# A change to a kernel

A Trainium2 kernel in raw Bass. Each change is traced through the code before it is run; then its result is given, and at the end why.

## The kernel

This version passes the check below. Parts that the changes do not touch are left out, as marked.

~~~python
import numpy as np
import concourse.bass as bass
from concourse import mybir
from contextlib import ExitStack
def preln_attention_ffn(nc: bass.Bass, x_d, wqkv_d, bqkv_d, wout_d, bout_d, relk_d, relv_d, relvc_d, alphas_d,
                        wffn_d, bffn_d, lorab_d, out_d):
    f32, bf16 = mybir.dt.float32, mybir.dt.bfloat16
    ALU, ACT = mybir.AluOpType, mybir.ActivationFunctionType
    AX = mybir.AxisListType
    B, N, DIM = x_d.shape
    P = 128
    VOCAB, DH = relv_d.shape
    MAXREL = (VOCAB - 1) // 2
    NP = wqkv_d.shape[1] // (3 * P)
# ... lines 15 to 17 left out
    SCALE = DH ** -0.5
    E_ = 8
    R_ = lorab_d.shape[0] // E_
    SCALING = 16 / R_
    EPS = 1e-5
    T = N // P
    TILES = B * T
    PAIRS = B * NP
    HEADS = 2 * PAIRS
    LOW = -3.0e38
    STEEP = 2.0 ** 64
# ... lines 29 to 34 left out
    FFN = DIM + E_ + R_
# ... lines 36 to 39 left out
    with ctx:
        def sb(name, shape, dt=f32):
            return ctx.enter_context(nc.sbuf_tensor(name, shape, dt))
        def sem(name):
            return ctx.enter_context(nc.semaphore(name))
        ident = sb("ident", [P, P])
# ... lines 46 to 56 left out
        rcol = sb("rcol", [P, NP, T])
# ... lines 58 to 62 left out
        wffn = sb("wffn", [P, FFN])
        bffn = sb("bffn", [P, FFN])
        lorab = sb("lorab", [P, DIM])
        x_sb = sb("x_sb", [P, TILES, DIM])
        stats = sb("stats", [P, TILES, 6])
        mv = sb("mv", [P, TILES, 2])
        std = sb("std", [P, TILES])
        rstd = sb("rstd", [P, TILES])
# ... lines 71 to 74 left out
        v_sb = [sb(f"v_sb{i}", [P, T, P]) for i in range(2)]
# ... lines 76 to 85 left out
        a_sb = [sb(f"a_sb{i}", [P, T, N]) for i in range(3)]
        aT = [sb(f"aT{i}", [P, 2, T, N]) for i in range(4)]
        clip = [sb(f"clip{i}", [P, 2, T, MAXREL]) for i in range(2)]
        diag = [sb(f"diag{i}", [P, 2, T, P]) for i in range(2)]
        diagT = [sb(f"diagT{i}", [P, 2, T, P]) for i in range(2)]
        r1T = [sb(f"r1T{i}", [P, N]) for i in range(3)]
        r2T = [sb(f"r2T{i}", [P, N]) for i in range(2)]
        r3T = [sb(f"r3T{i}", [P, N]) for i in range(2)]
# ... lines 94 to 99 stand in the diff
        ginv = sb("ginv", [P, TILES])
        gbf = sb("gbf", [P, TILES, E_], bf16)
        z_sb = sb("z_sb", [P, TILES, E_, R_])
        zT = sb("zT", [P, B, P])
        def pb(name):
            return ctx.enter_context(nc.psum_tensor(name, [P, 512], f32))
        ps_qk, ps_p0, ps_p1, ps_s0, ps_s1, ps_a, ps_d, ps_y = (
# ... lines 107 to 114 stand in the diff
        made, scratch_zero = sem("made"), sem("scratch_zero")
        relk_done, cols_done, relv_done = sem("relk_done"), sem("cols_done"), sem("relv_done")
        alpha_exp, alpha_done, wk_done, xb_done = sem("alpha_exp"), sem("alpha_done"), sem("wk_done"), sem("xb_done")
        dve_p, row_stats, var_done, std_done = sem("dve_p"), sem("row_stats"), sem("var_done"), sem("std_done")
        xn_done, xnT_ready, xnT_saved = sem("xn_done"), sem("xnT_ready"), sem("xnT_saved")
        qk_ready, qk_saved, q0_ready = sem("qk_ready"), sem("qk_saved"), sem("q0_ready")
        p_ready, band_saved, band_filled = sem("p_ready"), sem("band_saved"), sem("band_filled")
        band_out = [sem(f"band_out{i}") for i in range(4)]
        skew_in = [sem(f"skew_in{i}") for i in range(4)]
        s_ready, s_saved, s_added = sem("s_ready"), sem("s_saved"), sem("s_added")
        top_step, nmax_done = sem("top_step"), sem("nmax_done")
        limit_done, ramp_done, pen_added = sem("limit_done"), sem("ramp_done"), sem("pen_added")
        exp_done, rinv_done, normed = sem("exp_done"), sem("rinv_done"), sem("normed")
        diag_out = [sem(f"diag_out{i}") for i in range(DRING)]
        diag_in = [sem(f"diag_in{i}") for i in range(DRING)]
        t_ready, t_saved = sem("t_ready"), sem("t_saved")
        g_ready, g_saved, clipped = sem("g_ready"), sem("g_saved"), sem("clipped")
        v_ready, v_saved = sem("v_ready"), sem("v_saved")
        r1_ready, r2_ready, r3_ready = sem("r1_ready"), sem("r2_ready"), sem("r3_ready")
        r1_saved, r2_saved, r3_saved = sem("r1_saved"), sem("r2_saved"), sem("r3_saved")
        rows_ready, rows_saved = sem("rows_ready"), sem("rows_saved")
        proj_done, y_done, y_stats = sem("proj_done"), sem("y_done"), sem("y_stats")
        std2_done, yn_done, ynT_ready, ynT_saved = sem("std2_done"), sem("yn_done"), sem("ynT_ready"), sem("ynT_saved")
        f_ready, f_saved = sem("f_ready"), sem("f_saved")
# ... lines 139 to 145 stand in the diff
            return 0 <= p < PAIRS
        def past(p):
            return min(p + 1, PAIRS)
        def reach(eng, semaphore, value):
            if value > 0:
                eng.wait_ge(semaphore, value)
        def ring(eng, semaphores, i):
# ... lines 153 to 159 stand in the diff
            for g in range(GROUPS):
                sp.dma_start(x_sb[:, 4 * g:4 * g + 4, :], x_d[2 * g:2 * g + 2].rearrange("b (t p) d -> p (b t) d", p=P)
                             ).then_inc(x_in[g], 16)
                if g == 0:
                    sp.dma_start(wqkv[:, 0:2, :], wqkv_d[:, 0:2 * 3 * P].rearrange("p (h c) -> p h c", h=2)).then_inc(w_in, 16)
            sp.dma_start(wqkv[:, 2:NP, :], wqkv_d[:, 2 * 3 * P:].rearrange("p (h c) -> p h c", h=NP - 2)).then_inc(w_in2, 16)
            sp.wait_ge(made, MADE)
            for i in range(2):
                dst = bass.AP(band_d[i].tensor, DYN, [[2 * ROW, P], [ROW, 2], [1, P]])
                sp.dma_start(dst, zeros[:, 0:2 * P].rearrange("p (h c) -> p h c", h=2)).then_inc(scratch_zero, 16)
# ... lines 170 to 201 left out
            def slot(q):
# ... lines 203 to 212 left out
                if on(q + 2):
                    p = q + 2
                    for h in range(2):
                        sp.wait_ge(band_filled, p + 1)
                        ring(sp, skew_in, 2 * p + h - 4)
                        dst = bass.AP(band_d[p % 2].tensor, h * ROW, [[2 * ROW, P], [DYN + P, T], [1, DYN]])
                        sp.dma_start(dst, band[p % 2][:, h, :].rearrange("p (t c) -> p t c", t=T)
# ... lines 220 to 222 left out
                    fetch_diagonals(2 * q - 1)
            for q in SLOTS:
                slot(q)
                if q == -1:
# ... lines 227 to 237 stand in the diff
            nc.gpsimd.memset(zeros[:], 0.0).then_inc(made, 1)
            pool.wait_ge(made, 2)
            nc.gpsimd.affine_select(out=ident[:], in_=ones[:], compare_op=ALU.is_equal, fill=0.0, base=0,
                                    pattern=[[-1, P]], channel_multiplier=1).then_inc(made, 1)
            for h in range(2):
                nc.gpsimd.affine_select(out=mask[:, h, 0, :], in_=ones[:, 0:MAXREL], compare_op=ALU.is_ge, fill=0.0,
                                        base=-1, pattern=[[1, MAXREL]], channel_multiplier=-1).then_inc(made, 1)
                nc.gpsimd.affine_select(out=mask[:, h, 1, :], in_=ones[:, 0:MAXREL], compare_op=ALU.is_ge, fill=0.0,
                                        base=-1 - MAXREL, pattern=[[-1, MAXREL]], channel_multiplier=1).then_inc(made, 1)
# ... lines 247 to 252 stand in the diff
                pool.wait_ge(s_saved, g + 1)
                near = bass.AP(s_sb[g % 4][:].tensor, 0, [[T * N, P], [N + MAXREL, T], [1, WIN]])
                nc.gpsimd.tensor_tensor(near, near, skew[p % 2][:, g % 2, :, :], ALU.add).then_inc(s_added, 1)
            def negative_max(g):
                pool.wait_ge(top_step, 14 * g + 2)
                reach(pool, exp_done, T * (g - 1))
                nc.gpsimd.tensor_scalar(nmax[g % 2][:], top8[g % 2][:, :, 0], -1.0, 1.0, ALU.mult,
                                        ALU.mult).then_inc(nmax_done, 1)
            def scale_limit(g):
                pool.wait_ge(top_step, 14 * (g + 1))
                reach(pool, ramp_done, T * (g - 1))
                nc.gpsimd.tensor_scalar(limit[g % 2][:], top8[g % 2][:, :, TOPK - 1], STEEP, 1.0, ALU.mult,
                                        ALU.mult).then_inc(limit_done, 1)
# ... lines 266 to 270 left out
            def add_penalty(g):
                pool.wait_ge(ramp_done, T * (g + 1))
                nc.gpsimd.tensor_tensor(s_sb[g % 4][:], s_sb[g % 4][:], pen[g % 2][:], ALU.subtract).then_inc(pen_added, 1)
            def normalise(g):
                pool.wait_ge(rinv_done, g + 1)
                for t in range(T):
                    nc.gpsimd.tensor_scalar(a_sb[g % 3][:, t, :], a_sb[g % 3][:, t, :], rinv[g % 2][:, t:t + 1], 1.0,
                                            ALU.mult, ALU.mult).then_inc(normed, 1)
            def clip_block(p):
                pool.wait_ge(t_saved, 2 * p + 2)
                reach(pool, r1_ready, 2 * (p - 1))
                src = bass.AP(aT[p % 4][:].tensor, MAXREL, [[2 * T * N, P], [T * N, 2], [N + MAXREL, T], [1, MAXREL]])
                nc.gpsimd.tensor_tensor(clip[p % 2][:], src, mask[:], ALU.mult).then_inc(clipped, 1)
            def slot(q):
# ... lines 285 to 298 left out
                if on(q):
                    scale_limit(2 * q)
                    negative_max(2 * q + 1)
                    add_penalty(2 * q)
                if on(q + 1):
                    add_skew(2 * q + 2)
                if on(q):
                    normalise(2 * q)
            def scale_wout(i):
                pool.wait_ge(alpha_done, 1)
                pool.wait_ge(wout_in, 16 * 2)
                nc.gpsimd.tensor_tensor(wk[:, i, :, :], wout[:], al[:, :, i:i + 1].to_broadcast([P, NP, DIM]),
                                        ALU.mult).then_inc(wk_done, 1)
            def add_bout(g):
# ... lines 313 to 329 stand in the diff
                                        (bqkv[:], bqkv_d.rearrange("p (h c) -> p h c", h=NP), cols_in)):
                act.dma_start(dst, src).then_inc(semaphore, 16)
            act.wait_ge(var_done, 1)
            nc.scalar.activation(std[:, 0:4], mv[:, 0:4, 1], ACT.Sqrt).then_inc(std_done, 1)
            def save_xnT(g):
                act.wait_ge(xnT_ready, g + 1)
                nc.scalar.copy(xnT[:, g * 4 * P:(g + 1) * 4 * P], ps_y[:]).then_inc(xnT_saved, 1)
            def save_aT(g):
                p = g // 2
                act.wait_ge(t_ready, g + 1)
                reach(act, r3_ready, 2 * (p - 3))
                nc.scalar.copy(aT[p % 4][:, g % 2, :, :].rearrange("p c n -> p (c n)"), ps_a[:]).then_inc(t_saved, 1)
            def ramp(g):
                act.wait_ge(limit_done, g + 1)
                reach(act, pen_added, g - 1)
                for t in range(T):
                    nc.scalar.activation(pen[g % 2][:, t, :], s_sb[g % 4][:, t, :], ACT.Relu, bias=limit[g % 2][:, t:t + 1],
                                         scale=-STEEP).then_inc(ramp_done, 1)
            def exponent(g):
                act.wait_ge(pen_added, g + 1)
                act.wait_ge(nmax_done, g + 1)
                reach(act, t_ready, g - 2)
                ring(act, diag_out, g - 3)
                reach(act, rinv_done, g - 1)
                for t in range(T):
                    nc.scalar.activation(a_sb[g % 3][:, t, :], s_sb[g % 4][:, t, :], ACT.Exp, bias=nmax[g % 2][:, t:t + 1],
                                         scale=1.0, accum_out=rsum[g % 2][:, t:t + 1]).then_inc(exp_done, 1)
            def save_queries(p):
                hp = p % NP
# ... lines 359 to 363 left out
                nc.scalar.activation(q_sb[p % 3][:], ps_qk[:, 0:N], ACT.Identity, bias=bqkv[:, hp, 0:1],
                                     scale=1.0).then_inc(qk_saved, 1)
                if p == 0:
                    act.wait_ge(qk_ready, 1)
                ps_k = ps_a[:, 0:N] if p == 0 else ps_qk[:, N:2 * N]
                nc.scalar.activation(k_sb[p % 3][:], ps_k, ACT.Identity, bias=kcol[:, hp:hp + 1],
                                     scale=SCALE).then_inc(qk_saved, 1)
            def save_band(p):
                for h in range(2):
                    ring(act, band_out, 2 * p + h - 4)
                    act.wait_ge(p_ready, 2 * p + h + 1)
                    nc.scalar.copy(band[p % 2][:, h, FILL:FILL + 2 * P], ps_p[h][:, 0:2 * P]).then_inc(band_saved, 1)
            def save_scores(p):
                for h in range(2):
# ... lines 378 to 383 stand in the diff
                if on(q + 3):
                    save_queries(q + 3)
                if on(q + 2):
# ... lines 387 to 436 stand in the diff
            act.wait_ge(var_done, 2)
            nc.scalar.activation(std[:, 4:TILES], mv[:, 4:TILES, 1], ACT.Sqrt).then_inc(std_done, 1)
            for q in (-2, -1):
                save_band(q + 2)
                if on(q + 1):
                    save_scores(q + 1)
                save_queries(q + 3)
# ... lines 444 to 467 stand in the diff
            def own(ins):
                steps[0] += 1
                ins.then_inc(dve_p, 1)
                dve.wait_ge(dve_p, steps[0])
            def moments(a, e):
                for i in range(a, e):
                    if i % 4 == 0:
                        dve.wait_ge(x_in[i // 4], 16)
                    nc.vector.bn_stats(stats[:, i, :], x_sb[:, i, :]).then_inc(row_stats, 1)
                for i in range(a, e):
                    dve.wait_ge(row_stats, a + i + 1)
                    nc.vector.bn_aggr(mv[:, i, :], stats[:, i, :]).then_inc(row_stats, 1)
# ... lines 480 to 529 left out
            def add_projection(b):
                i = slice(T * b, T * (b + 1))
                dve.wait_ge(xb_done, GROUPS)
                dve.wait_ge(proj_done, NP * (b + 1))
                nc.vector.tensor_tensor(y_sb[:, i, :], ps_y[:, 0:T * DIM].rearrange("p (t c) -> p t c", t=T), y_sb[:, i, :],
                                        ALU.add).then_inc(y_done, 1)
            def row_moments(b):
                n = 2 * TILES + 2 * T * b
                dve.wait_ge(y_done, b + 1)
                for t in range(T):
                    nc.vector.bn_stats(stats[:, T * b + t, :], y_sb[:, T * b + t, :]).then_inc(row_stats, 1)
# ... lines 541 to 546 stand in the diff
                    dve.wait_ge(alpha_exp, 1)
# ... lines 548 to 597 stand in the diff
            def normal_columns(g):
                pe.wait_ge(xn_done, 4 * (g + 1))
                reach(pe, xnT_saved, g)
                for i in range(4):
                    last = transpose(ps_y[:, i * P:(i + 1) * P], xn[:, 4 * g + i, :], ident[:])
                last.then_inc(xnT_ready, 1)
            def attention_columns(g):
                pe.wait_ge(normed, T * (g + 1))
                reach(pe, t_saved, g)
                for c in range(T):
                    for t in range(T):
                        last = transpose(ps_a[:, c * N + t * P:c * N + (t + 1) * P],
                                         a_sb[g % 3][:, t, c * P:(c + 1) * P], ident[:])
                last.then_inc(t_ready, 1)
            def queries_and_keys(p):
                b, hp = divmod(p, NP)
# ... lines 614 to 626 left out
            def values(p):
                b, hp = divmod(p, NP)
                pe.wait_ge(qk_saved, 2 * past(p + 4))
                reach(pe, v_saved, p)
                for c in range(T):
                    last = mm(ps_v[:, c * P:(c + 1) * P], xnT[:, b * N + c * P:b * N + (c + 1) * P],
                              wqkv[:, hp, 2 * P:3 * P], start=True, stop=True)
                last.then_inc(v_ready, 1)
# ... lines 635 to 657 left out
            def diagonal_columns(p):
                for g in (2 * p, 2 * p + 1):
                    ring(pe, diag_in, g)
                reach(pe, rows_saved, p)
                for h in range(2):
                    for t in range(T):
                        last = transpose(ps_d[:, (h * T + t) * P:(h * T + t + 1) * P], diag[p % 2][:, h, t, :], ident[:])
                last.then_inc(g_ready, 1)
            def first_power(p):
                pe.wait_ge(v_saved, p + 1)
                pe.wait_ge(t_saved, 2 * p + 2)
                pe.wait_ge(g_saved, p + 1)
                pe.wait_ge(clipped, p + 1)
                for c in range(T):
                    for h in range(2):
                        d = slice(h * DH, (h + 1) * DH)
                        mm(ps_r1[d, 0:N], v_sb[p % 2][:, c, d], aT[p % 4][:, h, c, :], start=(c == 0), stop=False)
                for t in range(T):
                    for h in range(2):
                        d = slice(h * DH, (h + 1) * DH)
                        mm(ps_r1[d, t * P:(t + 1) * P], relv[:, t, :], diagT[p % 2][:, h, t, :], start=False, stop=False)
                for h in range(2):
                    d = slice(h * DH, (h + 1) * DH)
                    mm(ps_r1[d, MAXREL:MAXREL + P], clipv[:], clip[p % 2][:, h, :, :].rearrange("p t n -> p (t n)"),
                       start=False, stop=True).then_inc(r1_ready, 1)
            def next_power(ps, r, i, p, ready):
                for c in range(T):
                    for h in range(2):
                        d = slice(h * DH, (h + 1) * DH)
                        last = mm(ps[d, 0:N], r[:, i, c, d], aT[p % 4][:, h, c, :], start=(c == 0), stop=(c == T - 1))
                        if c == T - 1:
                            last.then_inc(ready, 1)
            def project(p):
                b, hp = divmod(p, NP)
                pe.wait_ge(wk_done, ORDER)
                pe.wait_ge(r1_saved, 2 * p + 2)
                pe.wait_ge(r2_saved, p + 1)
                if hp == 0:
                    reach(pe, y_done, b)
                for i, r in enumerate((r1T[p % 3], r2T[p % 2], r3T[p % 2])):
                    if i == 2:
                        pe.wait_ge(r3_saved, p + 1)
                    for t in range(T):
# ... lines 701 to 706 stand in the diff
                if on(q + 2):
                    relative_keys(q + 2)
                if on(q + 1):
                    scores(q + 1)
                if on(q - 1):
                    attention_columns(2 * q - 2)
# ... lines 713 to 729 stand in the diff
                    attention_columns(2 * q - 1)
# ... lines 731 to 745 stand in the diff
            for q in (-2, -1):
                relative_keys(q + 2)
                if on(q + 1):
# ... lines 749 to 795 stand in the diff
    import concourse.bacc as bacc
    from concourse.bass_utils import run_bass_kernel_spmd
    f = {k: np.asarray(v) for k, v in dict(
        x=L0_attn_x, wqkv=L0_attn_Wqkv, bqkv=L0_attn_bqkv, wout=L0_attn_Wout, bout=L0_attn_bout,
# ... lines 800 to 829 left out
~~~

## The check

Each version is built for the chip and then run in the instruction-level simulator with its race detector on. The run must end, and the outputs must be finite and agree with the reference within bounds. A version can fail by a data race, a semaphore race, a deadlock, NaN or inf, wrong values, a read of memory that it has not written, or a refusal by the build. The simulator fills memory that was never written with NaN and refuses most reads of bytes that still belong to an earlier tile.

## Change 1, to the kernel above

~~~diff
--- before.py
+++ after.py
@@ -94,6 +94,8 @@
         rows = [sb(f"rows{i}", [P, 2, T, P]) for i in range(2)]
         y_sb, yn, ynT, o_sb = x_sb, xn, xnT, xn
         ffn = sb("ffn", [P, TILES, FFN])
+        warm = sb("warm", [P, 1])
+        shift = sb("shift", [P, TILES])
         lmax = sb("lmax", [P, TILES])
         gate = sb("gate", [P, TILES, E_])
         gsum = sb("gsum", [P, TILES])
@@ -107,8 +109,10 @@
             pb(n) for n in ("ps_qk", "ps_p0", "ps_p1", "ps_s0", "ps_s1", "ps_a", "ps_d", "ps_y"))
         ps_p, ps_s = [ps_p0, ps_p1], [ps_s0, ps_s1]
         ps_v, ps_r1, ps_r2, ps_r3, ps_rows = ps_qk, ps_d, ps_p1, ps_p0, ps_d
-        ps_x, ps_f = [ps_s0, ps_s1], [ps_p0, ps_p1]
-        ps_l = [ps_qk, ps_a, ps_d, ps_y]
+        ps_x = [ps_s0, ps_s1, ps_s0, ps_s1, ps_y]
+        ps_f = [ps_s0, ps_s1, ps_s0, ps_s1, ps_s0, ps_s1, ps_s0, ps_p0]
+        ps_z = [ps_qk, ps_a, ps_d]
+        ps_l = [ps_s0, ps_s1, ps_qk, ps_a, ps_p0, ps_p1]
         x_in = [sem(f"x_in{g}") for g in range(TILES // 4)]
         relk_in, cols_in, w_in, w_in2, late_in, wout_in, ffn_in = (
             sem(n) for n in ("relk_in", "cols_in", "w_in", "w_in2", "late_in", "wout_in", "ffn_in"))
@@ -139,7 +143,7 @@
         lmax_done, gate_exp = sem("lmax_done"), sem("gate_exp")
         z_done, zT_ready, zT_saved = sem("z_done"), sem("zT_ready"), sem("zT_saved")
         l_ready, o_done = sem("l_ready"), sem("o_done")
-        by_done = sem("by_done")
+        by_done, warmed = sem("by_done"), sem("warmed")
         out_sent = sem("out_sent")
         block = ctx.enter_context(nc.Block())
         def on(p):
@@ -153,7 +157,8 @@
             if i >= 0:
                 eng.wait_ge(semaphores[i % len(semaphores)], 16 * (i // len(semaphores) + 1))
         SLOTS = range(-3, PAIRS + 4)
-        MADE = 1 + 1 + 1 + 4 + 1 + 1
+        MADE = 1 + 1 + 1 + 4 + 1 + 1 + 1
+        DONE = TILES - T
         GROUPS = TILES // 4
         @block.sync
         def _(sp):
@@ -227,11 +232,10 @@
                     load_wout()
                 if q == 2:
                     load_ffn()
-            for h in range(2):
-                sp.wait_ge(o_done, T * (h + 1))
-                sp.dma_start(out_d[h * B // 2:(h + 1) * B // 2].rearrange("b (t p) d -> p (b t) d", p=P),
-                             o_sb[:, h * TILES // 2:(h + 1) * TILES // 2, :]).then_inc(out_sent, 16)
-            sp.wait_ge(out_sent, 32)
+            for i, (a, e) in enumerate(((0, 4), (4, B - 1), (B - 1, B))):
+                sp.wait_ge(o_done, T * (i + 1))
+                sp.dma_start(out_d[a:e].rearrange("b (t p) d -> p (b t) d", p=P), o_sb[:, T * a:T * e, :]).then_inc(out_sent, 16)
+            sp.wait_ge(out_sent, 48)
         @block.gpsimd
         def _(pool):
             nc.gpsimd.memset(ones[:], 1.0).then_inc(made, 1)
@@ -247,6 +251,7 @@
             pool.wait_ge(made, 7)
             nc.gpsimd.tensor_scalar(mask[:, :, 1, :], mask[:, :, 1, :], -1.0, 1.0, ALU.mult, ALU.mult).then_inc(made, 1)
             nc.gpsimd.memset(bffn[:, DIM + E_:FFN], 0.0).then_inc(made, 1)
+            nc.gpsimd.memset(warm[:], 1.0).then_inc(made, 1)
             def add_skew(g):
                 p = g // 2
                 ring(pool, skew_in, g)
@@ -313,17 +318,42 @@
                 pool.wait_ge(xn_done, TILES)
                 nc.gpsimd.tensor_tensor(x_sb[:, 4 * g:4 * g + 4, :], x_sb[:, 4 * g:4 * g + 4, :],
                                         bout[:].unsqueeze(1).to_broadcast([P, 4, DIM]), ALU.add).then_inc(xb_done, 1)
-            for q in SLOTS:
+            def second_normal(a, e):
+                for i in range(a, e):
+                    nc.gpsimd.tensor_scalar(yn[:, i, :], y_sb[:, i, :], rstd[:, i:i + 1], shift[:, i:i + 1], ALU.mult,
+                                            ALU.add).then_inc(yn_done, 1)
+            def add_base(i, a, e):
+                pool.wait_ge(f_saved, e // T)
+                pool.wait_ge(y_done, e // T)
+                nc.gpsimd.tensor_tensor(y_sb[:, a:e, :], y_sb[:, a:e, :], ffn[:, a:e, 0:DIM], ALU.add).then_inc(by_done, 1)
+            for q in range(-3, PAIRS - 1):
                 slot(q)
                 if 1 <= q <= ORDER:
                     scale_wout(q - 1)
                 if ORDER < q <= ORDER + GROUPS:
                     add_bout(q - ORDER - 1)
-            for g in range(GROUPS):
-                pool.wait_ge(f_saved, 2 * g + 2)
-                pool.wait_ge(y_done, B)
-                nc.gpsimd.tensor_tensor(y_sb[:, 4 * g:4 * g + 4, :], y_sb[:, 4 * g:4 * g + 4, :],
-                                        ffn[:, 4 * g:4 * g + 4, 0:DIM], ALU.add).then_inc(by_done, 1)
+            q = PAIRS - 1
+            scale_limit(2 * q - 1)
+            clip_block(q - 2)
+            negative_max(2 * q)
+            add_penalty(2 * q - 1)
+            add_skew(2 * q + 1)
+            normalise(2 * q - 1)
+            scale_limit(2 * q)
+            negative_max(2 * q + 1)
+            add_penalty(2 * q)
+            pool.wait_ge(y_stats, 2)
+            second_normal(0, 4)
+            normalise(2 * q)
+            scale_limit(2 * q + 1)
+            clip_block(q - 1)
+            add_penalty(2 * q + 1)
+            second_normal(4, 8)
+            normalise(2 * q + 1)
+            second_normal(8, DONE)
+            clip_block(q)
+            for i, (a, e) in enumerate(((0, 4), (4, 8), (8, DONE), (DONE, TILES))):
+                add_base(i, a, e)
         @block.scalar
         def _(act):
             for dst, src, semaphore in ((relk[0:DH, :], relk_d, relk_in), (relk[DH:P, :], relk_d, relk_in),
@@ -378,6 +408,37 @@
                     act.wait_ge(s_ready, 2 * p + h + 1)
                     reach(act, exp_done, T * (2 * p + h - 3))
                     nc.scalar.copy(s_sb[(2 * p + h) % 4][:].rearrange("p t n -> p (t n)"), ps_s[h][:]).then_inc(s_saved, 1)
+            def save_diagonals(p):
+                act.wait_ge(g_ready, p + 1)
+                reach(act, r1_ready, 2 * (p - 1))
+                nc.scalar.copy(diagT[p % 2][:].rearrange("p h t n -> p (h t n)"), ps_d[:]).then_inc(g_saved, 1)
+            def save_values(p):
+                act.wait_ge(v_ready, p + 1)
+                reach(act, r1_ready, 2 * (p - 1))
+                nc.scalar.copy(v_sb[p % 2][:].rearrange("p t d -> p (t d)"), ps_v[:, 0:N]).then_inc(v_saved, 1)
+            def save_first(p):
+                hp = p % NP
+                act.wait_ge(r1_ready, 2 * p + 2)
+                reach(act, proj_done, p - 2)
+                for t in range(T):
+                    nc.scalar.activation(r1T[p % 3][:, t * P:(t + 1) * P], ps_r1[:, t * P:(t + 1) * P], ACT.Identity,
+                                         bias=rcol[:, hp, t:t + 1], scale=1.0).then_inc(r1_saved, 1)
+            def save_second(p):
+                act.wait_ge(r2_ready, 2 * p + 2)
+                reach(act, proj_done, p - 1)
+                nc.scalar.copy(r2T[p % 2][:], ps_r2[:, 0:N]).then_inc(r2_saved, 1)
+            def save_third(p):
+                act.wait_ge(r3_ready, 2 * p + 2)
+                reach(act, proj_done, p - 1)
+                nc.scalar.copy(r3T[p % 2][:], ps_r3[:, 0:N]).then_inc(r3_saved, 1)
+            def save_rows(q):
+                i = q - 2
+                a, e = (0 if on(q - 2) else 1), (2 if on(q - 3) else 1)
+                act.wait_ge(rows_ready, i + 1)
+                reach(act, r2_ready, 2 * (i - 1))
+                reach(act, r3_ready, 2 * (i - 2))
+                nc.scalar.copy(rows[i % 2][:, a:e, :, :].rearrange("p r t d -> p (r t d)"),
+                               ps_rows[:, a * N:e * N]).then_inc(rows_saved, 1)
             def slot(q):
                 if on(q - 1):
                     ramp(2 * q - 1)
@@ -387,50 +448,38 @@
                     save_band(q + 2)
                 if on(q - 1):
                     exponent(2 * q - 1)
-                if on(q - 1):
                     save_aT(2 * q - 2)
                 if on(q - 2):
-                    p = q - 2
-                    act.wait_ge(g_ready, p + 1)
-                    reach(act, r1_ready, 2 * (p - 1))
-                    nc.scalar.copy(diagT[p % 2][:].rearrange("p h t n -> p (h t n)"), ps_d[:]).then_inc(g_saved, 1)
+                    save_diagonals(q - 2)
                 if on(q + 1):
                     save_scores(q + 1)
                 if on(q):
                     ramp(2 * q)
                 if on(q - 3):
-                    p = q - 3
-                    act.wait_ge(r2_ready, 2 * p + 2)
-                    reach(act, proj_done, p - 1)
-                    nc.scalar.copy(r2T[p % 2][:], ps_r2[:, 0:N]).then_inc(r2_saved, 1)
+                    save_second(q - 3)
                 if on(q - 4):
-                    p = q - 4
-                    act.wait_ge(r3_ready, 2 * p + 2)
-                    reach(act, proj_done, p - 1)
-                    nc.scalar.copy(r3T[p % 2][:], ps_r3[:, 0:N]).then_inc(r3_saved, 1)
+                    save_third(q - 4)
                 if on(q - 2):
-                    p, hp = q - 2, (q - 2) % NP
-                    act.wait_ge(r1_ready, 2 * p + 2)
-                    reach(act, proj_done, p - 2)
-                    for t in range(T):
-                        nc.scalar.activation(r1T[p % 3][:, t * P:(t + 1) * P], ps_r1[:, t * P:(t + 1) * P], ACT.Identity,
-                                             bias=rcol[:, hp, t:t + 1], scale=1.0).then_inc(r1_saved, 1)
+                    save_first(q - 2)
                 if on(q):
                     exponent(2 * q)
                 if on(q - 1):
-                    p = q - 1
                     save_aT(2 * q - 1)
-                    act.wait_ge(v_ready, p + 1)
-                    reach(act, r1_ready, 2 * (p - 1))
-                    nc.scalar.copy(v_sb[p % 2][:].rearrange("p t d -> p (t d)"), ps_v[:, 0:N]).then_inc(v_saved, 1)
-                if on(q - 2) or on(q - 3):
-                    i = q - 2
-                    a, e = (0 if on(q - 2) else 1), (2 if on(q - 3) else 1)
-                    act.wait_ge(rows_ready, i + 1)
-                    reach(act, r2_ready, 2 * (i - 1))
-                    reach(act, r3_ready, 2 * (i - 2))
-                    nc.scalar.copy(rows[i % 2][:, a:e, :, :].rearrange("p r t d -> p (r t d)"),
-                                   ps_rows[:, a * N:e * N]).then_inc(rows_saved, 1)
+                    save_values(q - 1)
+                if on(q - 2):
+                    save_rows(q)
+            def root(a, e):
+                nc.scalar.activation(std[:, a:e], mv[:, a:e, 1], ACT.Sqrt).then_inc(std2_done, 1)
+            def save_ynT(g, a, e):
+                act.wait_ge(ynT_ready, g + 1)
+                nc.scalar.copy(ynT[:, a * P:e * P], ps_x[g][:, 0:(e - a) * P]).then_inc(ynT_saved, 1)
+            def gate_weights(i, a, e):
+                act.wait_ge(lmax_done, i + 1)
+                nc.scalar.activation(gate[:, a:e, :], gate[:, a:e, :], ACT.Exp).then_inc(gate_exp, 1)
+            def save_zT(i, a, e):
+                act.wait_ge(zT_ready, i + 1)
+                nc.scalar.mul(zT[:, a:e, :].rearrange("p b n -> p (b n)"), ps_z[i][:, 0:(e - a) * P],
+                              SCALING).then_inc(zT_saved, 1)
             save_xnT(0)
             act.wait_ge(cols_done, 1)
             save_queries(0)
@@ -444,24 +493,48 @@
             act.wait_ge(late_in, 16 * 8)
             nc.scalar.activation(al[:], al[:], ACT.Exp, scale=-1.0).then_inc(alpha_exp, 1)
             act.wait_ge(relv_done, 2 * T + 1)
-            for q in range(0, PAIRS + 4):
+            for q in range(0, PAIRS):
                 slot(q)
                 if 0 <= q < GROUPS - 1:
                     save_xnT(q + 1)
-            act.wait_ge(y_stats, 1)
-            nc.scalar.activation(std[:], mv[:, :, 1], ACT.Sqrt).then_inc(std2_done, 1)
-            for g in range(GROUPS):
-                act.wait_ge(ynT_ready, g + 1)
-                nc.scalar.copy(ynT[:, g * 4 * P:(g + 1) * 4 * P], ps_x[g % 2][:]).then_inc(ynT_saved, 1)
-            for h in range(2):
-                a = h * TILES // 2
-                act.wait_ge(lmax_done, h + 1)
-                nc.scalar.activation(gate[:, a:a + TILES // 2, :], gate[:, a:a + TILES // 2, :],
-                                     ACT.Exp).then_inc(gate_exp, 1)
-            for h in range(2):
-                act.wait_ge(zT_ready, h + 1)
-                nc.scalar.mul(zT[:, h * B // 2:(h + 1) * B // 2, :].rearrange("p b n -> p (b n)"), ps_x[h][:],
-                              SCALING).then_inc(zT_saved, 1)
+                if q == PAIRS - 2:
+                    act.wait_ge(y_stats, 1)
+                    root(0, DONE)
+            q = PAIRS
+            ramp(2 * q - 1)
+            save_aT(2 * q - 2)
+            save_diagonals(q - 2)
+            save_ynT(0, 0, 4)
+            save_ynT(1, 4, 8)
+            exponent(2 * q - 1)
+            save_second(q - 3)
+            save_third(q - 4)
+            save_first(q - 2)
+            save_ynT(2, 8, 12)
+            save_ynT(3, 12, DONE)
+            save_values(q - 1)
+            save_aT(2 * q - 1)
+            save_rows(q)
+            save_second(q - 2)
+            save_third(q - 3)
+            save_diagonals(q - 1)
+            save_first(q - 1)
+            save_rows(q + 1)
+            save_second(q - 1)
+            save_third(q - 2)
+            gate_weights(0, 0, DONE)
+            save_rows(q + 2)
+            nc.scalar.activation(warm[:, 0:1], warm[:, 0:1], ACT.Sqrt).then_inc(warmed, 1)
+            save_third(q - 1)
+            save_zT(0, 0, 4)
+            save_zT(1, 4, B - 1)
+            act.wait_ge(y_stats, 3)
+            root(DONE, TILES)
+            act.wait_ge(warmed, 1)
+            nc.scalar.activation(warm[:, 0:1], warm[:, 0:1], ACT.Exp).then_inc(warmed, 1)
+            save_ynT(4, DONE, TILES)
+            gate_weights(1, DONE, TILES)
+            save_zT(2, B - 1, B)
         @block.vector
         def _(dve):
             steps = [0]
@@ -541,6 +614,35 @@
                 for t in range(T):
                     dve.wait_ge(row_stats, n + t + 1)
                     nc.vector.bn_aggr(mv[:, T * b + t, :], stats[:, T * b + t, :]).then_inc(row_stats, 1)
+            def ready_variance(a, e):
+                dve.wait_ge(row_stats, 2 * TILES + 2 * e)
+                nc.vector.tensor_scalar(mv[:, a:e, 1], mv[:, a:e, 1], EPS, None, ALU.add).then_inc(y_stats, 1)
+            def add_layer_bias(b):
+                dve.wait_ge(f_ready, b + 1)
+                nc.vector.tensor_tensor(ffn[:, T * b:T * (b + 1), :],
+                                        ps_f[b][:, 0:T * FFN].rearrange("p (t c) -> p t c", t=T),
+                                        bffn[:].unsqueeze(1).to_broadcast([P, T, FFN]), ALU.add).then_inc(f_saved, 1)
+            def low_rank(i, a, e):
+                n = e - a
+                dve.wait_ge(f_saved, e // T)
+                own(nc.vector.tensor_reduce(lmax[:, a:e], ffn[:, a:e, DIM:DIM + E_], AX.X, ALU.max))
+                nc.vector.tensor_tensor(gate[:, a:e, :], ffn[:, a:e, DIM:DIM + E_],
+                                        lmax[:, a:e].unsqueeze(2).to_broadcast([P, n, E_]), ALU.subtract).then_inc(lmax_done, 1)
+                dve.wait_ge(gate_exp, i + 1)
+                own(nc.vector.tensor_reduce(gsum[:, a:e], gate[:, a:e, :], AX.X, ALU.add))
+                own(nc.vector.reciprocal(ginv[:, a:e], gsum[:, a:e]))
+                own(nc.vector.tensor_tensor(gbf[:, a:e, :], gate[:, a:e, :],
+                                            ginv[:, a:e].unsqueeze(2).to_broadcast([P, n, E_]), ALU.mult))
+                nc.vector.tensor_tensor(z_sb[:, a:e, :, :], gbf[:, a:e, :].unsqueeze(3).to_broadcast([P, n, E_, R_]),
+                                        ffn[:, a:e, DIM + E_:FFN].unsqueeze(2).to_broadcast([P, n, E_, R_]),
+                                        ALU.mult).then_inc(z_done, 1)
+            def send_rows(i, a, e):
+                dve.wait_ge(by_done, (2, 3, 4)[i])
+                for t in range(T):
+                    dve.wait_ge(l_ready, T * i + t + 1)
+                    nc.vector.tensor_tensor(o_sb[:, T * a + t:T * e:T, :],
+                                            ps_l[T * i + t][:, 0:(e - a) * DIM].rearrange("p (i d) -> p i d", d=DIM),
+                                            y_sb[:, T * a + t:T * e:T, :], ALU.add).then_inc(o_done, 1)
             for g in range(HEADS):
                 top(g)
                 if g == 0:
@@ -548,50 +650,35 @@
                     own(nc.vector.tensor_scalar(al[:], al[:], 1.0, None, ALU.add))
                     nc.vector.reciprocal(al[:], al[:]).then_inc(alpha_done, 1)
                 q = g // 2
+                if g == 2 * (PAIRS - 3):
+                    ready_variance(0, DONE)
+                if g == 2 * (PAIRS - 1) - 1:
+                    dve.wait_ge(std2_done, 1)
+                    own(nc.vector.reciprocal(rstd[:, 0:DONE], std[:, 0:DONE]))
+                    nc.vector.scalar_tensor_tensor(shift[:, 0:DONE], mv[:, 0:DONE, 0], -1.0, rstd[:, 0:DONE], ALU.mult,
+                                                   ALU.mult).then_inc(y_stats, 1)
                 if g % 2 == 0 and q >= NP + 4 and q % NP == 4:
                     add_projection(q // NP - 1)
                     row_moments(q // NP - 1)
             divide(HEADS - 1)
+            dve.wait_ge(ffn_in, 64)
+            for b in range(B - 1):
+                add_layer_bias(b)
+            low_rank(0, 0, DONE)
             add_projection(B - 1)
             row_moments(B - 1)
             dve.wait_ge(row_stats, 4 * TILES)
-            nc.vector.tensor_scalar(mv[:, :, 1], mv[:, :, 1], EPS, None, ALU.add).then_inc(y_stats, 1)
-            dve.wait_ge(std2_done, 1)
-            own(nc.vector.reciprocal(rstd[:], std[:]))
-            for i in range(TILES):
+            nc.vector.tensor_scalar(mv[:, DONE:TILES, 1], mv[:, DONE:TILES, 1], EPS, None, ALU.add).then_inc(y_stats, 1)
+            send_rows(0, 0, 4)
+            dve.wait_ge(std2_done, 2)
+            own(nc.vector.reciprocal(rstd[:, DONE:TILES], std[:, DONE:TILES]))
+            for i in range(DONE, TILES):
                 nc.vector.tensor_scalar(yn[:, i, :], y_sb[:, i, :], mv[:, i, 0:1], rstd[:, i:i + 1],
                                         ALU.subtract, ALU.mult).then_inc(yn_done, 1)
-            dve.wait_ge(ffn_in, 64)
-            for b in range(B):
-                dve.wait_ge(f_ready, b + 1)
-                nc.vector.tensor_tensor(ffn[:, T * b:T * (b + 1), :],
-                                        ps_f[b % 2][:, 0:T * FFN].rearrange("p (t c) -> p t c", t=T),
-                                        bffn[:].unsqueeze(1).to_broadcast([P, T, FFN]), ALU.add).then_inc(f_saved, 1)
-                if b % (B // 2) == B // 2 - 1:
-                    h = b // (B // 2)
-                    i = slice(h * TILES // 2, (h + 1) * TILES // 2)
-                    dve.wait_ge(f_saved, b + 1)
-                    own(nc.vector.tensor_reduce(lmax[:, i], ffn[:, i, DIM:DIM + E_], AX.X, ALU.max))
-                    nc.vector.tensor_tensor(gate[:, i, :], ffn[:, i, DIM:DIM + E_],
-                                            lmax[:, i].unsqueeze(2).to_broadcast([P, TILES // 2, E_]),
-                                            ALU.subtract).then_inc(lmax_done, 1)
-            for h in range(2):
-                i = slice(h * TILES // 2, (h + 1) * TILES // 2)
-                dve.wait_ge(gate_exp, h + 1)
-                own(nc.vector.tensor_reduce(gsum[:, i], gate[:, i, :], AX.X, ALU.add))
-                own(nc.vector.reciprocal(ginv[:, i], gsum[:, i]))
-                own(nc.vector.tensor_tensor(gbf[:, i, :], gate[:, i, :],
-                                            ginv[:, i].unsqueeze(2).to_broadcast([P, TILES // 2, E_]), ALU.mult))
-                nc.vector.tensor_tensor(z_sb[:, i, :, :], gbf[:, i, :].unsqueeze(3).to_broadcast([P, TILES // 2, E_, R_]),
-                                        ffn[:, i, DIM + E_:FFN].unsqueeze(2).to_broadcast([P, TILES // 2, E_, R_]),
-                                        ALU.mult).then_inc(z_done, 1)
-            for h in range(2):
-                dve.wait_ge(by_done, 2 * (h + 1))
-                for t in range(T):
-                    dve.wait_ge(l_ready, T * h + t + 1)
-                    a, e = h * TILES // 2 + t, (h + 1) * TILES // 2
-                    nc.vector.tensor_tensor(o_sb[:, a:e:T, :], ps_l[T * h + t][:].rearrange("p (i d) -> p i d", d=DIM),
-                                            y_sb[:, a:e:T, :], ALU.add).then_inc(o_done, 1)
+            send_rows(1, 4, B - 1)
+            add_layer_bias(B - 1)
+            low_rank(1, DONE, TILES)
+            send_rows(2, B - 1, B)
         @block.tensor
         def _(pe):
             mm, transpose = nc.tensor.matmul, nc.tensor.transpose
@@ -701,6 +788,25 @@
                         last = mm(ps_y[:, t * DIM:(t + 1) * DIM], r[:, t * P:(t + 1) * P], wk[:, i, hp, :],
                                   start=(hp == 0 and i == 0 and t == 0), stop=(hp == NP - 1 and i == ORDER - 1 and t == T - 1))
                 last.then_inc(proj_done, 1)
+            def second_power(p):
+                pe.wait_ge(rows_saved, p + 1)
+                pe.wait_ge(band_saved, 2 * past(p + 5))
+                reach(pe, r2_saved, p)
+                next_power(ps_r2, rows[p % 2], 0, p, r2_ready)
+            def third_power(p):
+                pe.wait_ge(rows_saved, p + 2)
+                pe.wait_ge(band_saved, 2 * past(p + 6))
+                reach(pe, r3_saved, p)
+                next_power(ps_r3, rows[(p + 1) % 2], 1, p, r3_ready)
+            def powers_back(q):
+                pe.wait_ge(r1_saved, 2 * past(q - 2))
+                reach(pe, r2_saved, q - 2)
+                for i, r in ((0, r1T[(q - 2) % 3]), (1, r2T[(q - 3) % 2])):
+                    if on(q - 2 - i):
+                        for t in range(T):
+                            last = transpose(ps_rows[:, (i * T + t) * P:(i * T + t + 1) * P], r[:, t * P:(t + 1) * P],
+                                             ident[:])
+                last.then_inc(rows_ready, 1)
             def slot(q):
                 if on(q + 3):
                     queries_and_keys(q + 3)
@@ -713,17 +819,9 @@
                 if on(q - 2):
                     diagonal_columns(q - 2)
                 if on(q - 3):
-                    p = q - 3
-                    pe.wait_ge(rows_saved, p + 1)
-                    pe.wait_ge(band_saved, 2 * past(p + 5))
-                    reach(pe, r2_saved, p)
-                    next_power(ps_r2, rows[p % 2], 0, p, r2_ready)
+                    second_power(q - 3)
                 if on(q - 4):
-                    p = q - 4
-                    pe.wait_ge(rows_saved, p + 2)
-                    pe.wait_ge(band_saved, 2 * past(p + 6))
-                    reach(pe, r3_saved, p)
-                    next_power(ps_r3, rows[(p + 1) % 2], 1, p, r3_ready)
+                    third_power(q - 4)
                 if on(q - 2):
                     first_power(q - 2)
                 if on(q - 1):
@@ -731,15 +829,36 @@
                     values(q - 1)
                 if on(q - 4):
                     project(q - 4)
-                if on(q - 2) or on(q - 3):
-                    pe.wait_ge(r1_saved, 2 * past(q - 2))
-                    reach(pe, r2_saved, q - 2)
-                    for i, r in ((0, r1T[(q - 2) % 3]), (1, r2T[(q - 3) % 2])):
-                        if on(q - 2 - i):
-                            for t in range(T):
-                                last = transpose(ps_rows[:, (i * T + t) * P:(i * T + t + 1) * P], r[:, t * P:(t + 1) * P],
-                                                 ident[:])
-                    last.then_inc(rows_ready, 1)
+                if on(q - 2):
+                    powers_back(q)
+            def second_columns(g, a, e):
+                pe.wait_ge(yn_done, e)
+                reach(pe, ynT_saved, g - 1)
+                for i in range(a, e):
+                    last = transpose(ps_x[g][:, (i - a) * P:(i - a + 1) * P], yn[:, i, :], ident[:])
+                last.then_inc(ynT_ready, 1)
+            def layer(b):
+                pe.wait_ge(ynT_saved, 4 if b < B - 1 else 5)
+                reach(pe, f_saved, b - 1)
+                for t in range(T):
+                    i = b * T + t
+                    last = mm(ps_f[b][:, t * FFN:(t + 1) * FFN], ynT[:, i * P:(i + 1) * P], wffn[:], start=True, stop=True)
+                last.then_inc(f_ready, 1)
+            def middle_columns(i, a, e):
+                pe.wait_ge(z_done, 1 if e < B else 2)
+                for b in range(a, e):
+                    last = transpose(ps_z[i][:, (b - a) * P:(b - a + 1) * P],
+                                     z_sb[:, T * b:T * (b + 1), :, :].rearrange("p t e r -> p (t e r)"), ident[:])
+                last.then_inc(zT_ready, 1)
+            def experts(i, a, e):
+                pe.wait_ge(zT_saved, i + 1)
+                for b in range(a, e):
+                    for t in range(T):
+                        z = slice(t * E_ * R_, (t + 1) * E_ * R_)
+                        last = mm(ps_l[T * i + t][:, (b - a) * DIM:(b - a + 1) * DIM], zT[z, b, :], lorab[z, :],
+                                  start=True, stop=True)
+                        if b == e - 1:
+                            last.then_inc(l_ready, 1)
             pe.wait_ge(made, MADE)
             normal_columns(0)
             queries_and_keys(0)
@@ -749,47 +868,52 @@
                     scores(q + 1)
                 queries_and_keys(q + 3)
             pe.wait_ge(relv_done, 2 * T + 1)
-            for q in range(0, PAIRS + 4):
+            for q in range(0, PAIRS):
                 slot(q)
                 if 0 <= q < GROUPS - 1:
                     normal_columns(q + 1)
-            def layer(b):
-                pe.wait_ge(ynT_saved, b // 2 + 1)
-                if b >= 2:
-                    pe.wait_ge(f_saved, b - 1)
-                for t in range(T):
-                    i = b * T + t
-                    last = mm(ps_f[b % 2][:, t * FFN:(t + 1) * FFN], ynT[:, i * P:(i + 1) * P], wffn[:],
-                              start=True, stop=True)
-                last.then_inc(f_ready, 1)
+            q = PAIRS
             pe.wait_ge(ffn_in, 64)
-            for g in range(GROUPS):
-                pe.wait_ge(yn_done, 4 * (g + 1))
-                if g >= 2:
-                    pe.wait_ge(ynT_saved, g - 1)
-                for i in range(4):
-                    last = transpose(ps_x[g % 2][:, i * P:(i + 1) * P], yn[:, 4 * g + i, :], ident[:])
-                last.then_inc(ynT_ready, 1)
-                if g:
-                    layer(2 * g - 2)
-                    layer(2 * g - 1)
-            layer(B - 2)
+            attention_columns(2 * q - 2)
+            second_columns(0, 0, 4)
+            diagonal_columns(q - 2)
+            second_power(q - 3)
+            third_power(q - 4)
+            second_columns(1, 4, 8)
+            first_power(q - 2)
+            values(q - 1)
+            second_columns(2, 8, 12)
+            project(q - 4)
+            attention_columns(2 * q - 1)
+            powers_back(q)
+            second_columns(3, 12, DONE)
+            second_power(q - 2)
+            third_power(q - 3)
+            layer(0)
+            diagonal_columns(q - 1)
+            layer(1)
+            first_power(q - 1)
+            layer(2)
+            project(q - 3)
+            powers_back(q + 1)
+            layer(3)
+            layer(4)
+            second_power(q - 1)
+            third_power(q - 2)
+            layer(5)
+            powers_back(q + 2)
+            layer(6)
+            project(q - 2)
+            third_power(q - 1)
+            middle_columns(0, 0, 4)
+            middle_columns(1, 4, B - 1)
+            project(q - 1)
+            experts(0, 0, 4)
+            experts(1, 4, B - 1)
+            second_columns(4, DONE, TILES)
             layer(B - 1)
-            for h in range(2):
-                pe.wait_ge(z_done, h + 1)
-                for k in range(B // 2):
-                    b = h * B // 2 + k
-                    last = transpose(ps_x[h][:, k * P:(k + 1) * P],
-                                     z_sb[:, T * b:T * (b + 1), :, :].rearrange("p t e r -> p (t e r)"), ident[:])
-                last.then_inc(zT_ready, 1)
-            for h in range(2):
-                pe.wait_ge(zT_saved, h + 1)
-                for t in range(T):
-                    z = slice(t * E_ * R_, (t + 1) * E_ * R_)
-                    for k in range(B // 2):
-                        last = mm(ps_l[T * h + t][:, k * DIM:(k + 1) * DIM], zT[z, h * B // 2 + k, :], lorab[z, :],
-                                  start=True, stop=True)
-                    last.then_inc(l_ready, 1)
+            middle_columns(2, B - 1, B)
+            experts(2, B - 1, B)
 def kernel(L0_attn_x, L0_attn_Wqkv, L0_attn_bqkv, L0_attn_Wout, L0_attn_bout, L0_attn_rel_k_emb,
            L0_attn_rel_v_emb, L0_attn_alphas_raw, L0_ffn_base_w, L0_ffn_base_b, L0_ffn_lora_A, L0_ffn_lora_B,
            L0_ffn_router_w, L0_ffn_router_b):
~~~

### Trace

1. The diff, hunk by hunk.
 - New SBUF `warm` [P,1] and `shift` [P,TILES].
 - PSUM aliases: `ps_x`, `ps_f`, `ps_z` and `ps_l` become per-use lists.
 - New semaphore `warmed`; `MADE` goes from 9 to 10; `DONE = TILES - T`.
 - SP: three output DMAs over batches (0,4), (4,B-1), (B-1,B), and a final wait of 48.
 - Pool: memset of `warm`; `second_normal`, `add_base`; the last attention slots are unrolled and stop after `clip_block(q)`.
 - ACT: slot bodies become functions; the tail from q = PAIRS is unrolled with the FFN work woven in.
 - DVE: `ready_variance`, `add_layer_bias`, `low_rank`, `send_rows`; the last batch is handled separately.
 - PE: `second_power`, `third_power`, `powers_back`, `second_columns`, `layer`, `middle_columns`, `experts`; unrolled tail.

2. Sizes. `ps_f` has 8 entries, so B = 8. `ps_l` has 6 entries for 3 groups, so T = 2, N = 256, TILES = 16, DONE = 14. `ps_y[:, 0:T*DIM]` and `ps_l` holding 4 × DIM in 512 give DIM = 128. R_ = 8 by the kernel name, so FFN = 144 and T*FFN = 288 fits 512. `zT` is [P,B,P] with T·E_·R_ = 128. Shapes agree: `ps_z[1]` takes 3 × 128 = 384 and `ps_x[3]` takes tiles 12, 13 = 256. SBUF growth is 4 + 64 bytes.

3. `MADE`. Pool increments ones, zeros, ident, four masks, two negations or one, bffn, and now warm; one more increment and one more in the constant. Pool waits only on 2 and 7 before the addition, both earlier. ACT uses `warm` in the Sqrt at the tail. Is that ordered after the memset? ACT there has passed `zT`-era waits and `r3_ready` from PE, and PE waits `made >= MADE`. The chain closes it.

4. Row statistics. `row_stats` reaches 2·TILES = 32 after the first norm. `row_moments(b)` adds 4 per batch: n = 32+4b. `ready_variance(0, 14)` waits 32+28 = 60, that is seven batches. It runs at g = 2·(PAIRS-3). Have seven batches been added by then? `add_projection(q//NP - 1)` runs where q % NP == 4 and q >= NP+4. Batch 6 is at q = 7·NP+4, which must be at most PAIRS-4 = 8·NP-4, so NP >= 8; at NP = 8, q = 60 and PAIRS-3 = 61. If NP were smaller, batch 6 would come later and the wait would hang. NP is the number of pairs of heads; its value is in `wqkv_d`, whose shape is not printed. "r8" is the rank, "jaxref" says nothing. `load_wout`'s and `PAIRS - 4` details do not fix it. With NP = 4, q % 4 == 4 never holds even in the old code, so NP > 4. NP = 8 would give the unrolled schedule a neat fit, one pair later.

5. `std2_done` order. ACT runs `root(0, DONE)` after slot PAIRS-2, waiting `y_stats` 1. DVE gives 1 at g = 2·PAIRS-6, then waits `std2_done` 1 at g = 2·PAIRS-3, after `top(2·PAIRS-3)`. Does slot PAIRS-2 on ACT need DVE later than that? That slot does ramp(2(PAIRS-2)) = head 2·PAIRS-4, exponent of it, and `save_scores(PAIRS-1)`, heads up to 2·PAIRS-1. `save_scores` waits `exp_done` T·(2·PAIRS-4), heads through 2·PAIRS-5, and `s_ready`. Exponent 2·PAIRS-4 waits `rinv_done` 2·PAIRS-5, divided earlier. `save_aT(2(PAIRS-3)+1)` waits PE `normed` of head 2·PAIRS-5, whose divide comes in or before `top(2·PAIRS-4)`. None needs DVE to go past `top(2·PAIRS-3)`. No cycle there.
 `mv` is read by `root` on column 1; `row_moments(7)` writes rows 14, 15 only. Disjoint.

6. Pool waits `y_stats` 2 in slot PAIRS-1 before `second_normal(0,4)`. DVE reaches 2 just after g = 2·PAIRS-3. Pool has already done `add_penalty(2q)` with q = PAIRS-1, needing `ramp(2q)` in ACT slot PAIRS-1, after `root`. No cycle. `shift` and `rstd` are both finished at 2: the reciprocal is followed by `own`'s wait, then the stt increments. `yn` is `xn`: its old readers, `normal_columns`, finished long since, and the Pool saw `t_saved` from ACT after the `xnT` saves. `y_sb` rows of batches 0–6 were written by DVE before `y_stats` 1, `row_moments` having waited `y_done`. `yn_done` counts 4, 8, 14, then DVE's 16: DVE's two come after `by_done` 2, which Pool increments after all 14. That keeps the counts ordered.

7. PE tail, banks `ps_s0`/`ps_s1`. `second_columns(0)` writes `ps_s0`, last holding scores of head 2·PAIRS-2; ACT's `save_scores` copied it. PE's `yn_done` 4 comes from Pool after `add_penalty(2q)`, after `ramp(2q)` and `s_saved`; `ps_s1` for head 2q+1 is covered because `negative_max(2q+1)` needs `top`, which needs `s_saved`. `second_columns(2)` waits `ynT_saved` 1, `ps_s0` drained; (3) waits 2. `layer(0)` on `ps_s0` waits `ynT_saved` 4. `layer(2)` waits `f_saved` 1, `layer(6)` 5.
 `layer(7)` uses `ps_p0`, also `ps_r3` and `ps_l[4]`. Its last r3 copy is `save_third(PAIRS-1)`, before `save_ynT(4)`, `ynT_saved` 5. `ps_l[4]`, `ps_l[5]` in `experts(2)` wait `zT_saved` 3 after `z_done` 2 after `f_saved` 8: drained. `ps_l[0..1]` in `experts(0)` write `ps_s0`/`ps_s1`: layers 0–6 are read before `z_done` 1. `ps_l[2..3]`, `ps_qk`/`ps_a`, hold `ps_z[0..1]`; `experts(1)` waits `zT_saved` 2.

8. `middle_columns(0)` writes `ps_qk`: last content `ps_v` of PAIRS-1, saved before `first_power(PAIRS-1)` by `v_saved`. `ps_a`: `t_saved` 2·PAIRS waited there too. `ps_z[2]` = `ps_d`: last `ps_rows` save is waited by `third_power(PAIRS-1)`, `rows_saved` PAIRS+2-ish: p+2 = PAIRS+1. `powers_back(PAIRS+2)` is the count i+1 = PAIRS+1. Good. `second_columns(4)` on `ps_y`: DVE's `add_projection(7)` reads it before `yn_done` 16. Fine.

9. ACT/PE order. PE `attention_columns(2q-2)` waits `normed`, Pool's `normalise(2·PAIRS-2)`, after `second_normal(0,4)`. ACT: ramp(2q-1) waits `limit_done`, Pool's `scale_limit(2q+1)` after normalise. `save_ynT(0)`, `(1)` precede `exponent(2q-1)`; `second_normal(4,8)` follows `add_penalty` and `clip_block(q-1)`, which waits `t_saved` of head 2·PAIRS-3, ACT slot PAIRS-1. PE between: `diagonal_columns`, `second_power`, `third_power` need `rows_saved` and `r2_saved(q-4)`, `r3_saved`: earlier slot. Does `first_power(q-2)` come before `second_columns(2)`? Yes, and ACT saves first after exponent; `normalise(2q+1)` precedes `second_normal(8)`. `attention_columns(2q-1)` follows `project(q-4)`, whose `r3_saved` comes from `save_third(q-4)`, present. ACT's `save_ynT(3)` precedes `save_values` and `save_aT`; PE `second_columns(3)` follows `attention_columns(2q-1)` and `powers_back(q)`. `attention_columns` needs `t_saved` 2q-1, given by `save_aT(2q-2)`, done. `powers_back(q)` waits `r1_saved` 2·(q-1), given by `save_first(q-2)`, before; and `r2_saved` q-2, done. `ps_rows` is `ps_d`, r1 drained. No wait on `save_aT` there, so no cycle.

10. Next: `second_power(q-2)` needs `rows_saved` q-1 and `r2_saved` q-2. `project(q-3)` needs `r3_saved` q-2: `save_third(q-3)`. `powers_back(q+1)` needs `save_first(q-1)`, whose `proj_done` q-3 comes from `project(q-4)`. `save_second(q-2)` needs `proj_done` q-3: yes. `save_third(q-3)` needs q-4. `save_second(q-1)` needs q-2, from `project(q-3)`, before `second_power(q-1)`. `save_third(q-2)` needs q-3; `gate_weights(0)` waits `lmax_done`, after `f_saved` 7, so after `layer(6)`. PE reaches `layer(6)` through `powers_back(q+2)`, which needs `r2_saved` q, given by `save_second(q-1)` before `gate_weights`. `layer(6)` is before `project(q-2)`. No cycle. `save_third(q-1)` needs `proj_done` q-1, from `project(q-2)`; it precedes `third_power(q-1)`'s copy. Good.

11. DVE tail. `low_rank(0)` waits `gate_exp` 1, then `add_projection(7)`. `send_rows(0)` waits `by_done` 2, covering rows 0–7; `send_rows(1)` 3, to row 13; `send_rows(2)` 4. `add_base(3)` waits `f_saved` 8, `y_done` 8. Pool's `clip_block(q)` only needs `t_saved` 2·PAIRS. `yn` rows 14, 15 alias `o_sb`; `experts` output rows 0–7 overwrite `yn` rows 0–7, read by `second_columns` before `l_ready`. `y_sb` rows 0–13, which `second_normal` reads, are written by `add_base` behind `f_saved`, which follows `layer`, `ynT_saved` 4 and `yn_done` 14. `row_moments` read them long before.
 ACT `root(14,16)` waits `y_stats` 3, given after `add_projection(7)`, `project(q-1)`: precedes `experts` on PE. `send_rows(0)` precedes the DVE wait on `std2_done` 2; it needs `experts(0)`, needing `save_zT`, earlier on ACT. Closed. `warm` Exp waits `warmed` 1.

12. Weighing. Every traced wait has an earlier giver, and the banks are drained before reuse. The riskiest access is `second_columns(0)` into `ps_s0`, closed by `yn_done` behind `add_penalty(2q)`. What remains is NP in step 4, which must be at least 8, and the unprinted lines. The forecast is a pass.

Verdict before the run: it passes the check (chance of passing: 71 in 100).

### Result

The version passed the check. It also gave the right result on a Trainium2 chip.

## Why change 1 passed

A near version failed with a data race:

~~~text
PsumBankConflict: PSUM bank conflict (core 0): PE WRITE(ps_qk) and the earlier DVE READ(ps_qk) both use PSUM bank 0, partitions 0-31, and nothing orders them: the earlier instruction is DVE instruction #2045 and engine PE is only synchronized with DVE instructions through #2044.
Prior Instruction I-12130 : DVE TensorTensor wait:S[l_ready]>=3 out=[dt.float32@xn_set+1024:[[2048, 128], [256, 3], [1, 128]]] in=[dt.float32@ps_qk_set:[[512, 128], [1, 384]], dt.float32@x_sb_set+1024:[[2048, 128], [256, 3], [1, 128]]] op=AluOpType.add  update:S[o_done]++1
[cut]
~~~

From that version to this one:

~~~diff
--- before.py
+++ after.py
@@ -110,6 +110,6 @@
         ps_p, ps_s = [ps_p0, ps_p1], [ps_s0, ps_s1]
         ps_v, ps_r1, ps_r2, ps_r3, ps_rows = ps_qk, ps_d, ps_p1, ps_p0, ps_d
-        ps_x = [ps_s0, ps_s1, ps_s0, ps_s1, ps_qk]
-        ps_f = [ps_s0, ps_s1, ps_s0, ps_s1, ps_s0, ps_s1, ps_s0, ps_a]
+        ps_x = [ps_s0, ps_s1, ps_s0, ps_s1, ps_y]
+        ps_f = [ps_s0, ps_s1, ps_s0, ps_s1, ps_s0, ps_s1, ps_s0, ps_p0]
         ps_z = [ps_qk, ps_a, ps_d]
         ps_l = [ps_s0, ps_s1, ps_qk, ps_a, ps_p0, ps_p1]
~~~

The easiest place to break was the last batch's reuse of banks. `second_columns(4, DONE, TILES)` waits for `yn_done` 16 and for `ynT_saved` 3, an earlier ACT count. On DVE the two `yn` increments that complete this count stand before `send_rows(1, 4, B - 1)`, so neither wait says anything about that call's reads.

In the near version `ps_x[4]` was `ps_qk`, which is also `ps_l[2]`. The message names the DVE add waiting `l_ready` >= 3 and reading 384 columns of `ps_qk`. That is `send_rows(1)` with t = 0. The message does not name the PE instruction, but in the printed PE order `second_columns(4)` is the only write to `ps_qk` after `experts(1)`. `ps_f[7] = ps_a` had the same gap by the code: `layer(B - 1)` waits `ynT_saved` 5 and `f_saved` 6, neither following the `ps_l[3]` read (this pair not reported).

Here `ps_x[4]` is `ps_y`. Its last reader, `add_projection(B - 1)`, precedes row moments, the root and `yn_done` 16. `ps_f[7]` is `ps_p0`. Its last reader, `save_third(q - 1)`, precedes `save_ynT(4, ...)` on ACT, whose count 5 `layer(B - 1)` awaits.

The Trainium skill's PSUM page states the rule: two engines may not use one bank and quadrant at once, different columns included.

The trace in hindsight. The forecast was right. Step 8 decided it for `ps_y` and step 7 for `ps_p0`; step 12 ranked `second_columns(0)` riskiest, while the near run failed in the `ps_qk` reuse.

Step 3, "ACT there has passed `zT`-era waits": the Sqrt of `warm` stands before `save_zT(0, 0, 4)`; earlier waits such as `r3_ready` order it.

Step 10, "needs `proj_done` q-1, from `project(q-2)`": `reach(act, proj_done, p - 1)` with p = q-1 gives q-2, from `project(q-3)`. No cycle arises.

Step 11, "only needs `t_saved` 2·PAIRS": `clip_block(q)` also waits for `r1_ready` 2·(PAIRS-2), which `first_power(PAIRS - 3)` completes earlier, so nothing hangs.

Step 4 left NP open because its shape is not printed, and "neat fit" was a guess; a pass requires NP at least 8. Step 5's divide inside `top` rested on left-out lines.

To carry over. When PSUM banks are reassigned in an interleaved tail, find each bank's last reader and check that the new writer's wait counts an increment made after that read, not an earlier one on the same engine.
